# A change to a kernel

A Trainium2 kernel in raw Bass. Each change is traced through the code before it is run; then its result is given, and at the end why.

## The inputs

From the reference program:

~~~python
kernel_name = 'mk_macaron_d1_jaxref_r8_71fec9'
~~~

The reference program's inputs, by name, type and shape:

~~~text
L0_attn_x: float32 [4, 1024, 128]
L0_attn_norm1_scale: float32 [128]
L0_attn_norm2_scale: float32 [128]
L0_attn_Wq: float32 [128, 128]
L0_attn_bq: float32 [128]
L0_attn_Wk: float32 [128, 128]
L0_attn_bk: float32 [128]
L0_attn_Wv: float32 [128, 128]
L0_attn_bv: float32 [128]
L0_attn_Wg: float32 [128, 128]
L0_attn_bg: float32 [128]
L0_attn_Wo: float32 [128, 128]
L0_attn_bo: float32 [128]
L0_attn_router_W: float32 [128, 8]
L0_attn_router_b: float32 [8]
L0_attn_W1: float32 [8, 128, 512]
L0_attn_b1: float32 [8, 512]
L0_attn_W2: float32 [8, 512, 128]
L0_attn_b2: float32 [8, 128]
L0_ffn_router_w: float32 [16, 128]
L0_ffn_gate_up_w: float32 [16, 128, 256]
L0_ffn_down_w: float32 [16, 128, 128]
L0_ffn_shared_gate_w: float32 [256, 128]
L0_ffn_shared_up_w: float32 [256, 128]
L0_ffn_shared_down_w: float32 [128, 256]
~~~

## The kernel

This version passes the check below. Parts that the changes do not touch are left out, as marked.

~~~python
from contextlib import ExitStack
import numpy as np
import concourse.bass as bass
from concourse import mybir
P = 128
D = 128
BATCH = 4
SEQ_TILES = 8
TILES = BATCH * SEQ_TILES
TOKENS = TILES * P
LN_EPS = 1e-5
FFN_EXPERTS = 16
FFN_HID = 128
SHARED = 256
FFN_TILES = 2 * TOKENS // P + FFN_EXPERTS - 1
PAIRS = (FFN_TILES + 1) // 2
MOE_EXPERTS = 8
MOE_HID = 512
HID_CHUNKS = MOE_HID // P
CAPACITY = int(1.25 * (TOKENS / MOE_EXPERTS))
CAP_TILES = CAPACITY // P
MOE_TILES = MOE_EXPERTS * CAP_TILES
MOE_ROWS = MOE_TILES * P
assert CAP_TILES * P == CAPACITY
# ... lines 25 to 31 stand in the diff
DEN_EPS = 1e-6
F32 = mybir.dt.float32
BF16 = mybir.dt.bfloat16
F16 = mybir.dt.float16
I32 = mybir.dt.int32
ALU = mybir.AluOpType
ACT = mybir.ActivationFunctionType
AX = mybir.AxisListType.X
# ... lines 40 to 46 stand in the diff
for _name, _width in CONST_WIDTHS.items():
    CONST_AT[_name] = (_at, _at + _width)
    _at += _width
CONST_COLS = _at
CONST_FIRST = CONST_AT["restart"][0]
ID_SHIFT = TOKENS // 2
FAR = float(2 ** 20)
def constants():
    p = np.arange(P)
    c = {}
    c["ident"] = np.eye(P)
    c["headmask"] = (p[:, None] // DK == np.arange(D)[None] // DK)
    c["headcol"] = (p[:, None] // DK == np.arange(HEADS)[None])
    c["ones"] = np.ones((P, FFN_EXPERTS))
    c["rev"] = np.tile(FFN_EXPERTS - np.arange(FFN_EXPERTS), (P, 1))
# ... lines 62 to 67 stand in the diff
    angle = (np.arange(SEQ_TILES * P, dtype=np.float32)[:, None] * inv[None]).astype(np.float32)
    cos = np.cos(angle).reshape(SEQ_TILES, P, half).transpose(1, 0, 2)
    sin = np.sin(angle).reshape(SEQ_TILES, P, half).transpose(1, 0, 2)
    c["cos"] = np.concatenate([cos, cos], -1).reshape(P, -1)
    c["sin"] = np.concatenate([sin, -sin], -1).reshape(P, -1)
    c["minus_half"] = np.full((P, BATCH), -0.5)
    return np.concatenate([c[n].astype(np.float32) for n in CONST_WIDTHS], axis=1)
def constants16():
    p = np.arange(P)
    return np.concatenate([-1.0 * (p[:, None] >= p[None]), np.tile(p, (P, 1))], axis=1).astype(np.float16)
class Core:
    pass
class Linked:
    def __init__(self, eng, done):
        self.eng, self.done, self.n = eng, done, 0
    def __call__(self, ins):
        self.n += 1
        ins.then_inc(self.done, 1)
        self.eng.wait_ge(self.done, self.n)
class Scope:
    sems = []
    def __init__(self, nc, tag):
        self.nc, self.tag, self.stack = nc, tag, ExitStack()
# ... lines 91 to 94 left out
    def sb(self, name, shape, dt=F32):
        return self.stack.enter_context(self.nc.sbuf_tensor(f"{self.tag}_{name}", shape, dt))
    def ps(self, name, shape=(P, 512), dt=F32):
        return self.stack.enter_context(self.nc.psum_tensor(f"{self.tag}_{name}", list(shape), dt))
    def sem(self, name):
        Scope.sems.append(self.nc.alloc_semaphore(f"{self.tag}_{name}"))
        return Scope.sems[-1]
# ... lines 102 to 150 left out
        last = nc.vector.bn_stats(stats[:, b, :], x[:, b, :])
    link(last)
    for b in range(BATCH):
        last = nc.vector.bn_aggr(mean_var[:, b, :], stats[:, b, :])
    last.then_inc(ready, 1)
def top_two(nc, link, values, rev, one_hots, tops, scratch):
    same, first = scratch
# ... lines 158 to 163 left out
    for k in range(2):
        link(nc.vector.tensor_reduce(tops[k], values, axis=AX, op=ALU.max))
        link(nc.vector.tensor_tensor(same, values, by_row(tops[k]), ALU.is_equal))
        link(nc.vector.tensor_tensor(same, same, rank, ALU.mult))
        link(nc.vector.tensor_reduce(first, same, axis=AX, op=ALU.max))
        link(nc.vector.tensor_tensor(one_hots[k], rank, by_row(first), ALU.is_equal))
        if k == 0:
            link(nc.vector.scalar_tensor_tensor(values, one_hots[0], -1e30, values, ALU.mult, ALU.add))
class Returned:
    def __init__(self, s, rows, back_slot, gates):
        self.rows, self.back_slot, self.gates = rows, back_slot, gates
        self.got = [s.sb(f"back{k}", [P, 2, BATCH, D]) for k in range(2)]
        self.arrived = [s.sem(f"back_arrived{k}") for k in range(2)]
        self.started = 0
        self.used, self.half = s.sem("back_used"), s.sem("back_half")
    def gather_until(self, pool, count):
        for n in range(self.started, min(count, 2 * BATCH * SEQ_TILES)):
            j, (k, b) = n // (2 * BATCH), divmod(n % (2 * BATCH), BATCH)
            if j >= 2 and k == b == 0:
                pool.wait_ge(self.used, j - 1)
            t = SEQ_TILES * b + j
            pool.indirect_dma_start(
                out=self.got[j % 2][:, k, b, :], out_offset=None, in_=self.rows,
                in_offset=bass.IndirectOffsetOnAxis(ap=self.back_slot[:, k, t:t + 1], axis=0),
            ).then_inc(self.arrived[j % 2], 16)
        self.started = max(self.started, count)
    def add(self, nc, vec, x, j):
        vec.wait_ge(self.arrived[j % 2], 16 * 2 * BATCH * (j // 2 + 1))
        for k, done in enumerate((self.half, self.used)):
            for b in range(BATCH):
                t = SEQ_TILES * b + j
                last = nc.vector.scalar_tensor_tensor(
# ... lines 196 to 201 stand in the diff
            last = nc.tensor.matmul(down_ps[:, b * D:(b + 1) * D], hid[:, h, b * P:(b + 1) * P],
                                    core.shared_down[:, h, :], start=(h == 0), stop=(h == 1))
    return last
def ffn_front(nc, core, tag, combine=None, load=None):
    shared_steps = 0 if combine else SEQ_TILES - LATE
    lead = 1 if combine else 2
    choices_after = {2: (0, 2), 4: (2, 5), 6: (5, 7), 7: (7, 8)} if combine else {1: (0, 2), 3: (2, 4), 7: (4, 8)}
    with Scope(nc, tag) as s, nc.Block() as block:
# ... lines 210 to 218 left out
        same = s.sb("same", [P, BATCH, SEQ_TILES, FFN_EXPERTS])
        first = s.sb("first", [P, BATCH, SEQ_TILES])
        t_ps = [s.ps(f"t{k}") for k in range(2)]
        logits_ps, down_ps = s.ps("logits_ps"), s.ps("down_ps")
        gate_ps = [s.ps(f"gate_ps{k}") for k in range(2)]
        up_ps = [s.ps(f"up_ps{k}") for k in range(2)]
        stats_ready, rstd_ready, pool_step, vec_step = (s.sem(n) for n in ("stats_ready", "rstd_ready", "pool_step", "vec_step"))
        norm_ready, turned, turn_copied, logits_done, logits_read = (
            s.sem(n) for n in ("norm_ready", "turned", "turn_copied", "logits_done", "logits_read"))
# ... lines 228 to 240 stand in the diff
                sp.wait_ge(stored[k], 16 * (SEQ_TILES // 2))
        @block.gpsimd
        def _(pool):
# ... lines 244 to 252 stand in the diff
                    pool.wait_ge(norm_ready, j - 1)
                pool.tensor_tensor(rstd[j % 2][:], var_eps[:], core.c("minus_half"), ALU.pow).then_inc(rstd_ready, 1)
        @block.scalar
        def _(act):
            def copy_turned(j):
# ... lines 258 to 277 left out
        @block.vector
        def _(vec):
            link = Linked(vec, vec_step)
            vec.wait_ge(core.const_loaded, 16)
            def hidden(i, h):
# ... lines 283 to 286 left out
                nc.vector.tensor_tensor(hid[i % 2][:, h, :], gate[:, h, :], up_ps[h][:], ALU.mult).then_inc(hid_ready, 1)
# ... lines 288 to 299 left out
            def normalise(j):
                vec.wait_ge(rstd_ready, j + 1)
                if j >= 2:
                    vec.wait_ge(turned, j - 1)
                    vec.wait_ge(stored[j % 2], 16 * (j // 2))
# ... lines 305 to 332 left out
        def _(pe):
# ... lines 334 to 378 left out
def rank(nc, core, tag, pick, experts, tiles, capacity=None, load=None, late=()):
    cells = experts * TILES
    choices = 2 * TILES
    per_group = 8
    groups = choices // per_group
    pool_groups, act_groups = (1, 3, 6), (0, 2, 4, 5, 7)
    with Scope(nc, tag) as s, nc.Block() as block:
        both = s.sb("both", [P, experts, TILES], F16)
        upto = s.sb("upto", [P, experts, TILES])
        place = s.sb("place", [P, experts, TILES])
        work = s.sb("work", [P, experts, TILES])
        used_tiles, ends, base = (s.sb(n, [P, experts]) for n in ("used_tiles", "ends", "base"))
        rounded = s.sb("rounded", [P, experts], I32)
        picked = [s.sb(f"picked{k}", [P, TILES, experts]) for k in range(2)]
# ... lines 393 to 399 stand in the diff
        distance = [s.sb(f"distance{k}", [P, per_group, tiles], F16) for k in range(2)]
        minus_hi = s.sb("minus_hi", [P, choices])
# ... lines 402 to 407 stand in the diff
            up_ps, down_ps = [s.ps(f"up_ps{k}") for k in range(2)], s.ps("down_ps")
            up_done, hid_ready, down_done, x_updated = (s.sem(n) for n in ("up_done", "hid_ready", "down_done", "x_updated"))
        both_ready, counted, vec_step, hi_ready, lo_ready, hot_used, tokens_done = (
            s.sem(n) for n in ("both_ready", "counted", "vec_step", "hi_ready", "lo_ready", "hot_used", "tokens_done"))
        minus_hi_ready, act_step, act_hi_hot, pool_hi_hot = (s.sem(n) for n in ("minus_hi_ready", "act_step", "act_hi_hot", "pool_hi_hot"))
        whose_ready, whose_turned, tanh_done = (s.sem(n) for n in ("whose_ready", "whose_turned", "tanh_done"))
        by_expert = lambda ap: ap.rearrange("p t e -> p e t")
        flat = lambda ap: ap.rearrange("p e t -> p (e t)")
        @block.sync
        def _(sp):
            if load:
                load(sp)
        @block.scalar
        def _(act):
            if capacity is None:
                nc.scalar.activation(tanh[:], core.tops[:], ACT.Tanh, scale=0.5).then_inc(tanh_done, 1)
            act.wait_ge(core.rank_loaded, 16 * 2)
            act.wait_ge(minus_hi_ready, 1)
            for a, g in enumerate(act_groups):
                if a >= 2:
                    act.wait_ge(act_hi_hot, a - 1)
                for u in range(per_group):
                    n = g * per_group + u
                    last = nc.scalar.activation(distance[a % 2][:, u, :], core.const16[:, P:P + tiles], ACT.Abs, bias=minus_hi[:, n:n + 1])
                last.then_inc(act_step, 1)
                act.wait_ge(act_step, a + 1)
                nc.scalar.activation(hi_hot[g][:], distance[a % 2][:], ACT.Relu, scale=-1.0, bias=1.0).then_inc(act_hi_hot, 1)
        @block.gpsimd
        def _(pool):
            pool.wait_ge(place_ready, 1)
            pool.tensor_tensor(picked[1][:], pick[1], place[:].rearrange("p e t -> p t e"), ALU.mult).then_inc(pool_picked, 1)
            pool.wait_ge(hi_ready, 1)
            pool.wait_ge(core.rank_loaded, 16 * 2)
            for g in pool_groups:
                for u in range(per_group):
                    n = g * per_group + u
                    last = pool.tensor_scalar(hi_hot[g][:, u, :], core.const16[:, P:P + tiles], hi[:, n:n + 1], None, ALU.is_equal)
                last.then_inc(pool_hi_hot, 1)
        @block.vector
        def _(vec):
            link = Linked(vec, vec_step)
            def hidden(n):
                vec.wait_ge(up_done, n + 1)
                nc.vector.tensor_tensor(hid[:, n, :], core.late_gate[:, n, :], up_ps[n % 2][:], ALU.mult).then_inc(hid_ready, 1)
# ... lines 452 to 461 left out
            nc.vector.tensor_tensor(both[:], by_expert(pick[0]), by_expert(pick[1]), ALU.add).then_inc(both_ready, 1)
# ... lines 463 to 470 left out
            if capacity is None:
# ... lines 472 to 476 left out
                nc.vector.scalar_tensor_tensor(place[:], spread(base[:], TILES), float(P), place[:], ALU.mult, ALU.add).then_inc(place_ready, 1)
                vec.wait_ge(place_ready, 1)
                nc.vector.tensor_scalar(base[0:tiles, :], ends[0:tiles, :], core.c("part")[0:tiles, :], None,
                                        ALU.is_le, ALU.add, accum_out=whose[0:tiles, :]).then_inc(whose_ready, 1)
            else:
                link(nc.vector.tensor_scalar(work[:], place[:], float(capacity), FAR, ALU.is_ge, ALU.mult))
                link(nc.vector.tensor_tensor(place[:], place[:], work[:], ALU.add))
                nc.vector.tensor_tensor(place[:], place[:], spread(core.c("expert_base"), TILES), ALU.add).then_inc(place_ready, 1)
                vec.wait_ge(place_ready, 1)
            nc.vector.tensor_tensor(picked[0][:], pick[0], place[:].rearrange("p e t -> p t e"), ALU.mult).then_inc(picked_ready, 1)
            vec.wait_ge(picked_ready, 1)
            nc.vector.tensor_reduce(slot[:, 0, :], picked[0][:], axis=AX, op=ALU.add)
            vec.wait_ge(pool_picked, 1)
            link(nc.vector.tensor_reduce(slot[:, 1, :], picked[1][:], axis=AX, op=ALU.add))
            slots = slot[:].rearrange("p k t -> p (k t)")
# ... lines 492 to 494 left out
            nc.vector.tensor_copy(hi[:], hi_int[:]).then_inc(hi_ready, 1)
            nc.vector.tensor_scalar(minus_hi[:], hi_int[:], -1.0, None, ALU.mult).then_inc(minus_hi_ready, 1)
            link(nc.vector.tensor_copy(lo[:], lo_int[:]))
            for g in range(groups):
                if g >= 2:
                    vec.wait_ge(hot_used, g - 1)
                for u in range(per_group):
# ... lines 502 to 508 stand in the diff
                if 0 <= g - 3 and (g - 3) % 2 == 0 and (g - 3) // 2 < len(late):
                    update_x((g - 3) // 2)
            if capacity is None:
# ... lines 512 to 522 stand in the diff
                j, h = halves[n]
                if n >= 2:
                    pe.wait_ge(hid_ready, n - 1)
                nc.tensor.matmul(up_ps[n % 2][:], core.shared_up[:, h * P:(h + 1) * P], core.norm_t[:, j, :],
                                 start=True, stop=True).then_inc(up_done, 1)
# ... lines 528 to 531 left out
            if capacity is None:
                pe.wait_ge(whose_ready, 1)
                nc.tensor.matmul(whose_ps[0:1, 0:tiles], whose[0:tiles, :], core.c("ident")[0:tiles, 0:tiles],
# ... lines 535 to 537 left out
                up_of(1)
            for g in range(groups):
                pe.wait_ge(lo_ready, g + 1)
                for of, ready in ((pool_groups, pool_hi_hot), (act_groups, act_hi_hot)):
                    if g in of:
# ... lines 543 to 550 stand in the diff
                if g % 2 == 1 and g < 2 * len(late):
                    pe.wait_ge(hid_ready, g + 1)
                    if g >= 3:
                        pe.wait_ge(x_updated, g // 2)
                    shared_down_of(nc, core, hid[:, g - 1:g + 1, :], down_ps).then_inc(down_done, 1)
def ffn_experts(nc, core, tag, prepare=False):
    ring = 4
    width = lambda pair: min(2, FFN_TILES - 2 * pair)
    with Scope(nc, tag) as s, nc.Block() as block:
        rows = [s.sb(f"rows{k}", [P, 2, D]) for k in range(ring)]
# ... lines 561 to 565 left out
        t_ps = [s.ps(f"t_ps{k}") for k in range(2)]
        gu_ps = [s.ps(f"gu_ps{k}", [P, 2, 2 * FFN_HID]) for k in range(2)]
        ht_ps = [s.ps(f"ht_ps{k}") for k in range(2)]
        out_ps = [s.ps(f"out_ps{k}") for k in range(2)]
        arrived = [s.sem(f"arrived{k}") for k in range(ring)]
        stored = [s.sem(f"stored{k}") for k in range(2)]
        turned, turn_copied, gu_done, silu_done, hid_ready = (
            s.sem(n) for n in ("turned", "turn_copied", "gu_done", "silu_done", "hid_ready"))
        hid_turned, hid_copied, out_done, out_copied = (
            s.sem(n) for n in ("hid_turned", "hid_copied", "out_done", "out_copied"))
        stores = core.ffn_out_rows.rearrange("(a p) d -> p a d", p=P)
        if prepare:
            rest = s.sb("rest", [1, BIAS_COLS])
            bias_parts = s.sb("bias_parts", [1, 3, BIAS_COLS], BF16)
            split_step, bias_split, bias_stored = s.sem("split_step"), s.sem("bias_split"), s.sem("bias_stored")
        @block.gpsimd
        def _(pool):
            for i in range(PAIRS):
                if i >= ring:
                    pool.wait_ge(turned, i - ring + 1)
                for h in range(width(i)):
                    tile = 2 * i + h
                    pool.indirect_dma_start(
                        out=rows[i % ring][:, h, :], out_offset=None, in_=core.norm_rows,
                        in_offset=bass.IndirectOffsetOnAxis(ap=core.gather_id[:, tile:tile + 1], axis=0),
                    ).then_inc(arrived[i % ring], 16)
        @block.tensor
        def _(pe):
            expert = {}
            pe.wait_ge(core.experts_loaded, 16 * 2)
            for i in range(PAIRS + 3):
                if i < PAIRS:
                    pe.wait_ge(arrived[i % ring], 32 * (i // ring) + 16 * width(i))
# ... lines 599 to 618 left out
                if 0 <= q < PAIRS:
                    pe.wait_ge(hid_copied, q + 1)
                    if q >= 2:
                        pe.wait_ge(out_copied, q - 1)
# ... lines 623 to 627 left out
        def _(act):
            for i in range(PAIRS + 3):
                if i < PAIRS:
                    act.wait_ge(turned, i + 1)
                    if i >= 2:
                        act.wait_ge(gu_done, i - 1)
                    nc.scalar.activation(rows_t[i % 2][:, 0:width(i) * P], t_ps[i % 2][:, 0:width(i) * P], ACT.Copy).then_inc(turn_copied, 1)
                q = i - 1
                if 0 <= q < PAIRS:
                    act.wait_ge(gu_done, q + 1)
                    if q >= 2:
                        act.wait_ge(hid_ready, q - 1)
                    nc.scalar.activation(gate[q % 2][:, 0:width(q), :], gu_ps[q % 2][:, 0:width(q), 0:FFN_HID], ACT.Silu).then_inc(silu_done, 1)
                q = i - 3
                if 0 <= q < PAIRS:
                    act.wait_ge(out_done, q + 1)
                    if q >= 2:
                        act.wait_ge(stored[q % 2], 16 * (q // 2))
                    nc.scalar.activation(out[q % 2][:, 0:width(q), :], out_ps[q % 2][:, 0:width(q) * P].rearrange("p (h d) -> p h d", d=D),
                                         ACT.Copy).then_inc(out_copied, 1)
        @block.vector
        def _(vec):
# ... lines 650 to 657 left out
            for i in range(PAIRS + 2):
                q = i - 1
                if 0 <= q < PAIRS:
# ... lines 661 to 663 left out
                    nc.vector.tensor_tensor(hid[q % 2][:, 0:width(q), :], gate[q % 2][:, 0:width(q), :],
                                            gu_ps[q % 2][:, 0:width(q), FFN_HID:], ALU.mult).then_inc(hid_ready, 1)
# ... lines 666 to 669 left out
                        vec.wait_ge(out_done, q - 1)
                    nc.vector.tensor_copy(hid_t[q % 2][:, 0:width(q) * P], ht_ps[q % 2][:, 0:width(q) * P]).then_inc(hid_copied, 1)
        @block.sync
        def _(sp):
            if prepare:
# ... lines 675 to 682 stand in the diff
            for k in range(2):
                sp.wait_ge(stored[k], 16 * (PAIRS // 2))
class Ring:
    def __init__(self, s, name, plan):
        self.banks = [s.ps(f"{name}{k}") for k in range(2)]
        self.filled = [s.sem(f"{name}_filled{k}") for k in range(2)]
        self.emptied = [s.sem(f"{name}_emptied{k}") for k in range(2)]
        self.at = {use: divmod(n, 2) for n, use in enumerate(plan)}
# ... lines 691 to 706 left out
def attention(nc, core, tag, combine):
    S = SEQ_TILES
# ... lines 709 to 716 left out
    with Scope(nc, tag) as s, nc.Block() as block:
        back = Returned(s, *combine)
# ... lines 719 to 745 left out
        same = s.sb("same", [P, BATCH, S, MOE_EXPERTS])
# ... lines 747 to 750 left out
        ring = Ring(s, "ring", plan())
# ... lines 752 to 758 left out
        sig = {n: s.sem(n) for n in names}
        r2_stored = [s.sem(f"r2_stored{k}") for k in range(2)]
        rows = core.moe_rows.rearrange("(b j p) d -> j p b d", p=P, j=S)
# ... lines 762 to 765 left out
        def _(sp):
            for j in range(S):
                sp.wait_ge(sig["r2_ready"], j + 1)
                sp.dma_start(rows[j], r2[j % 2][:]).then_inc(r2_stored[j % 2], 16)
            for k in range(2):
                sp.wait_ge(r2_stored[k], 16 * (S // 2))
        @block.gpsimd
        def _(pool):
            link = Linked(pool, sig["pool_step"])
            half = core.c("minus_half")
            for i in range(first, end):
                j = i - 3
                if within(j):
# ... lines 779 to 782 left out
                    pool.tensor_tensor(rms2[:], mean_sq2[:], half, ALU.pow).then_inc(sig["rms2_ready"], 1)
                j = i + 2
                if within(j):
# ... lines 786 to 793 left out
                    pool.tensor_tensor(offset[j % 2][:], neg_mean[:], rms1[j % 2][:], ALU.mult).then_inc(sig["rms1_ready"], 1)
# ... lines 795 to 800 left out
        def _(act):
# ... lines 802 to 881 left out
        def _(vec):
# ... lines 883 to 889 left out
            def rotary(i, q):
# ... lines 891 to 896 left out
                nc.vector.tensor_tensor(two(sin_part), by_head, sin_of(i), ALU.mult).then_inc(sig["qk_read"], 1)
# ... lines 898 to 994 left out
        def _(pe):
# ... lines 996 to 1026 left out
            def project(j, q, bank, at, done, read):
# ... lines 1028 to 1036 left out
                last.then_inc(done, 1)
# ... lines 1038 to 1041 left out
            for i in range(first, end):
# ... lines 1043 to 1072 left out
                if within(i - 3):
                    ring.await_emptied(pe, "r2_t", i - 3)
                    ring.claim(pe, "logits", i - 3)
                    for b in range(BATCH):
                        last = nc.tensor.matmul(ring.bank("logits", i - 3)[:, b * MOE_EXPERTS:(b + 1) * MOE_EXPERTS],
# ... lines 1078 to 1087 left out
def moe_experts(nc, core, tag):
    half = CAPACITY // 2
    assert MOE_EXPERTS == SEQ_TILES
    split = 3
    parts = ((0, split), (split, CAP_TILES))
    with Scope(nc, tag) as s, nc.Block() as block:
        rows = [s.sb(f"rows{k}", [P, CAP_TILES, D]) for k in range(2)]
        rows_t = [s.sb(f"rows_t{k}", [P, CAPACITY]) for k in range(2)]
        hid = [s.sb(f"hid{k}", [P, HID_CHUNKS, CAPACITY]) for k in range(2)]
        out = [s.sb(f"out{k}", [P, CAP_TILES, D]) for k in range(2)]
        t_ps = [s.ps(f"t_ps{k}") for k in range(2)]
        hid_ps = [s.ps(f"hid_ps{k}") for k in range(4)]
        out_ps = [s.ps(f"out_ps{k}") for k in range(2)]
        arrived = [[s.sem(f"arrived{k}_{part}") for part in range(2)] for k in range(2)]
# ... lines 1102 to 1113 stand in the diff
                    n = e * CAP_TILES + t
                    pool.indirect_dma_start(
# ... lines 1116 to 1121 stand in the diff
                for k, (lo, hi) in enumerate(parts):
                    pe.wait_ge(arrived[e % 2][k], 16 * (hi - lo) * (e // 2 + 1))
                    if e >= 1:
                        pe.wait_ge(turn_copied, 2 * (e - 1) + k + 1)
                    for t in range(lo, hi):
                        last = nc.tensor.transpose(t_ps[k][:, (t - lo) * P:(t - lo + 1) * P], rows[e % 2][:, t, :], core.c("ident"))
                    last.then_inc(turned, 1)
            pe.wait_ge(core.moe_loaded, 16 * (1 + 2 * MOE_EXPERTS))
            turn(0)
            for e in range(MOE_EXPERTS):
                for u, (c, h) in enumerate(units):
# ... lines 1133 to 1136 left out
                    nc.tensor.matmul(hid_ps[n % 4][:, 0:half], core.w1[:, e, c * P:(c + 1) * P],
                                     rows_t[e % 2][:, h * half:(h + 1) * half], start=True, stop=True).then_inc(hid_done, 1)
                if e + 1 < MOE_EXPERTS:
                    turn(e + 1)
                pe.wait_ge(gelu_done, len(units) * (e + 1))
                for k, (lo, hi) in enumerate(parts):
                    if e >= 1:
                        pe.wait_ge(out_copied, 2 * (e - 1) + k + 1)
                    for t in range(lo, hi):
                        dst = out_ps[k][:, (t - lo) * D:(t - lo + 1) * D]
# ... lines 1147 to 1151 left out
        @block.scalar
        def _(act):
            act.wait_ge(core.moe_loaded, 16 * (1 + 2 * MOE_EXPERTS))
            for e in range(MOE_EXPERTS):
                for u, (c, h) in enumerate(units):
                    n = len(units) * e + u
                    act.wait_ge(hid_done, n + 1)
                    if u == 0 and e >= 2:
                        act.wait_ge(out_done, 2 * (e - 1))
                    bias = e * HID_CHUNKS + c
                    nc.scalar.activation(hid[e % 2][:, c, h * half:(h + 1) * half], hid_ps[n % 4][:, 0:half], ACT.Gelu,
                                         bias=core.b1[:, bias:bias + 1]).then_inc(gelu_done, 1)
        @block.vector
        def _(vec):
            def copy_turned(e):
                for k, (lo, hi) in enumerate(parts):
                    vec.wait_ge(turned, 2 * e + k + 1)
                    if e >= 2 and k == 0:
                        vec.wait_ge(hid_done, len(units) * (e - 1))
                    nc.vector.tensor_scalar(rows_t[e % 2][:, lo * P:hi * P], t_ps[k][:, 0:(hi - lo) * P], core.norm2[:], None, ALU.mult
                                            ).then_inc(turn_copied, 1)
            copy_turned(0)
            for e in range(MOE_EXPERTS):
                nc.vector.tensor_tensor(core.x[:, :, e, :], core.x[:, :, e, :], core.a1[:, :, e, :], ALU.add)
                if e + 1 < MOE_EXPERTS:
                    copy_turned(e + 1)
# ... lines 1178 to 1193 stand in the diff
        back = Returned(s, *combine)
        gate = s.sb("gate", [P, 2, BATCH * P])
        hid = [s.sb(f"hid{k}", [P, 2, BATCH * P]) for k in range(2)]
        gate_ps = [s.ps(f"gate_ps{k}") for k in range(2)]
        up_ps = [s.ps(f"up_ps{k}") for k in range(2)]
        down_ps = [s.ps(f"down_ps{k}") for k in range(2)]
        gate_done, up_done, silu_done, hid_ready, down_done, shared_added = (
            s.sem(n) for n in ("gate_done", "up_done", "silu_done", "hid_ready", "down_done", "shared_added"))
        out_stored = core.out_stored
        @block.gpsimd
        def _(pool):
            back.gather_until(pool, 2 * BATCH * SEQ_TILES)
        @block.scalar
        def _(act):
            for j in range(SEQ_TILES):
                for h in range(2):
                    act.wait_ge(gate_done, 2 * j + h + 1)
                    if j >= 1:
                        act.wait_ge(hid_ready, 2 * (j - 1) + h + 1)
                    nc.scalar.activation(gate[:, h, :], gate_ps[h][:], ACT.Silu).then_inc(silu_done, 1)
        @block.vector
        def _(vec):
            def hidden(j):
                for h in range(2):
                    vec.wait_ge(silu_done, 2 * j + h + 1)
                    vec.wait_ge(up_done, 2 * j + h + 1)
                    if h == 0 and j >= 2:
                        vec.wait_ge(down_done, j - 1)
                    nc.vector.tensor_tensor(hid[j % 2][:, h, :], gate[:, h, :], up_ps[h][:], ALU.mult).then_inc(hid_ready, 1)
            hidden(0)
            for j in range(SEQ_TILES):
                if j + 1 < SEQ_TILES:
                    hidden(j + 1)
                xj = core.x[:, :, j, :]
                vec.wait_ge(down_done, j + 1)
                nc.vector.scalar_tensor_tensor(
                    xj, down_ps[j % 2][:].rearrange("p (b d) -> p b d", d=D), 0.5, xj, ALU.mult, ALU.add
                ).then_inc(shared_added, 1)
                vec.wait_ge(shared_added, j + 1)
                back.add(nc, vec, xj, j)
        @block.tensor
        def _(pe):
            for i in range(SEQ_TILES + 1):
                for h in range(2 if i < SEQ_TILES else 0):
                    if i >= 1:
                        pe.wait_ge(silu_done, 2 * (i - 1) + h + 1)
                    nc.tensor.matmul(gate_ps[h][:], core.shared_gate[:, h * P:(h + 1) * P], core.norm_t[:, i, :],
                                     start=True, stop=True).then_inc(gate_done, 1)
                    if i >= 1:
                        pe.wait_ge(hid_ready, 2 * (i - 1) + h + 1)
                    nc.tensor.matmul(up_ps[h][:], core.shared_up[:, h * P:(h + 1) * P], core.norm_t[:, i, :],
                                     start=True, stop=True).then_inc(up_done, 1)
                q = i - 1
                if q >= 0:
                    pe.wait_ge(hid_ready, 2 * q + 2)
                    if q >= 2:
                        pe.wait_ge(shared_added, q - 1)
                    shared_down_of(nc, core, hid[q % 2], down_ps[q % 2]).then_inc(down_done, 1)
        @block.sync
        def _(sp):
            for j in range(SEQ_TILES):
                sp.wait_ge(back.used, j + 1)
                sp.dma_start(out_steps[j], core.x[:, :, j, :]).then_inc(out_stored, 16)
            sp.wait_ge(out_stored, 16 * SEQ_TILES)
def allocate(nc, stack):
    core = Core()
    def sb(name, shape, dt=F32):
        return stack.enter_context(nc.sbuf_tensor(f"core_{name}", shape, dt))
    core.x = sb("x", [P, BATCH, SEQ_TILES, D])
    core.a1 = sb("a1", [P, BATCH, SEQ_TILES, D])
    core.norm_t = core.a1[:].rearrange("p b j d -> p (b j d)").rearrange("p (j n) -> p j n", j=SEQ_TILES)
    core.const = sb("const", [P, CONST_COLS])
    core.gate_up = sb("gate_up", [P, FFN_EXPERTS, 2 * FFN_HID])
    core.down = sb("down", [P, FFN_EXPERTS, D])
    core.ffn_router = sb("ffn_router", [P, FFN_EXPERTS])
    core.shared_gate = sb("shared_gate", [P, SHARED])
    core.shared_up = sb("shared_up", [P, SHARED])
    core.shared_down = sb("shared_down", [P, 2, D])
    core.qkvg = sb("qkvg", [P, 4, D])
    core.wo = sb("wo", [P, D])
    core.norm1 = sb("norm1", [P, 1])
    core.norm2 = sb("norm2", [P, 1])
    core.moe_router = sb("moe_router", [P, MOE_EXPERTS])
    core.router_bias = sb("router_bias", [P, MOE_EXPERTS])
    core.b1 = sb("b1", [P, MOE_EXPERTS * HID_CHUNKS])
    core.w1 = sb("w1", [P, MOE_EXPERTS, MOE_HID])
    core.w2 = sb("w2", [P, MOE_EXPERTS, HID_CHUNKS, D])
    core.bias_row = sb("bias_row", [1, BIAS_COLS])
    core.bias3 = sb("bias3", [3, BIAS_COLS], BF16)
    core.const16 = sb("const16", [P, 2 * P], F16)
    core.zero = sb("zero", [P, D])
    core.ones16 = sb("ones16", [P, P], F16)
    core.ones_bf = sb("ones_bf", [3, P], BF16)
    core.pick_all = stack.enter_context(nc.sbuf_tensor("core_pick", [P, 2, TILES * FFN_EXPERTS], F32))
    core.late_gate = sb("late_gate", [P, 2 * LATE, BATCH * P])
    core.tops = sb("tops", [P, 2, TILES])
    core.logits = sb("logits", [P, TILES, MOE_EXPERTS])
    core.gates = sb("gates", [P, 2, TILES])
# ... lines 1292 to 1297 stand in the diff
    core.c = lambda name: core.const[:, CONST_AT[name][0]:CONST_AT[name][1]]
# ... lines 1299 to 1305 stand in the diff
    core.x_loaded = [sem(f"x_loaded{j}") for j in range(SEQ_TILES)]
    core.const_loaded, core.shared_loaded, core.rank_loaded = sem("const_loaded"), sem("shared_loaded"), sem("rank_loaded")
    core.experts_loaded, core.bias_loaded = sem("experts_loaded"), sem("bias_loaded")
    core.attention_loaded, core.moe_loaded = sem("attention_loaded"), sem("moe_loaded")
    core.out_stored = sem("out_stored")
def build(nc, w, x, out):
    Scope.sems = []
    with ExitStack() as stack:
# ... lines 1314 to 1320 stand in the diff
        ffn_experts(nc, core, "ffn1", prepare=True)
        free_semaphores(nc)
        attention(nc, core, "attn", ffn_back)
        rank(nc, core, "rank2", core.moe_pick, MOE_EXPERTS, MOE_TILES, CAPACITY)
        moe_experts(nc, core, "moe")
        ffn_front(nc, core, "front3", moe_back)
# ... lines 1327 to 1336 left out
def host_arrays(inputs):
    arrays = {"x": np.ascontiguousarray(inputs["L0_attn_x"]), "const": constants(), "const16": constants16()}
    for name, given in PLAIN.items():
        arrays[name] = np.ascontiguousarray(inputs[f"L0_attn_{given}"])
    b1 = arrays["b1"].reshape(MOE_EXPERTS * HID_CHUNKS, P)
    arrays["b1"] = np.ascontiguousarray(b1.T)
    for name, given in FFN_PLAIN.items():
        arrays[name] = np.ascontiguousarray(inputs[f"L0_ffn_{given}"])
    for name, given in FFN_TURNED.items():
        arrays[name] = np.ascontiguousarray(np.asarray(inputs[f"L0_ffn_{given}"]).T)
    return arrays
def kernel(**inputs):
# ... lines 1349 to 1357 left out
    got = run_bass_kernel_spmd(nc, [{f"in_{name}": a for name, a in arrays.items()}], core_ids=[0])
    return got.results[0]["result"]
~~~

## The check

Each version is built for the chip and then run in the instruction-level simulator with its race detector on. The run must end, and the outputs must be finite and agree with the reference within bounds. A version can fail by a data race, a semaphore race, a deadlock, NaN or inf, wrong values, a read of memory that it has not written, or a refusal by the build. The simulator fills memory that was never written with NaN and refuses most reads of bytes that still belong to an earlier tile.

## Change 1, to the kernel above

~~~diff
--- before.py
+++ after.py
@@ -25,7 +25,6 @@
 HEADS = 16
 DK = D // HEADS
 CHUNK = 64
-FRONT_AHEAD = 6
 LATE = 2
 ATTENTION_AHEAD = (3, 5, 5, 7, 8, 8, 8, 8)
 BIAS_COLS = 5 * D + MOE_EXPERTS * D
@@ -40,7 +39,7 @@
 CONST_WIDTHS = dict(
     ident=P, rev=FFN_EXPERTS, minus_half=BATCH,
     restart=FFN_EXPERTS * TILES, token_id=TILES, part=1, ones=FFN_EXPERTS,
-    expert_base=MOE_EXPERTS, headmask=D, headcol=HEADS, cos=SEQ_TILES * DK, sin=SEQ_TILES * DK,
+    expert_base=MOE_EXPERTS, token_code=TILES, empty_row=1, headmask=D, headcol=HEADS, cos=SEQ_TILES * DK, sin=SEQ_TILES * DK,
 )
 CONST_AT = {}
 _at = 0
@@ -62,6 +61,9 @@
     c["restart"] = np.tile((np.arange(FFN_EXPERTS * TILES) % TILES) != 0, (P, 1))
     c["token_id"] = P * np.arange(TILES)[None] + p[:, None] - ID_SHIFT
     c["part"] = p[:, None]
+    token = P * np.arange(TILES)[None] + p[:, None]
+    c["token_code"] = token - ID_SHIFT + (token >= ID_SHIFT)
+    c["empty_row"] = 2 * TOKENS + p[:, None] - ID_SHIFT
     c["expert_base"] = np.tile(CAPACITY * np.arange(MOE_EXPERTS), (P, 1))
     half = DK // 2
     inv = (1.0 / 10000.0 ** (np.arange(half, dtype=np.float32) / half)).astype(np.float32)
@@ -196,6 +198,27 @@
                     x[:, b, :], self.got[j % 2][:, k, b, :], self.gates[:, k, t:t + 1], x[:, b, :], ALU.mult, ALU.add)
             last.then_inc(done, 1)
             vec.wait_ge(done, j + 1)
+class PairRows:
+    def __init__(self, s, rows, gates, depth):
+        self.steps = rows[0:2 * TOKENS, :].rearrange("(k b j p) d -> j p (k b) d", p=P, j=SEQ_TILES, k=2)
+        self.gates, self.depth = gates, depth
+        self.got = [s.sb(f"pair{k}", [P, 2, BATCH, D]) for k in range(depth)]
+        self.arrived = [s.sem(f"pair_arrived{k}") for k in range(depth)]
+        self.used, self.half = s.sem("pair_used"), s.sem("pair_half")
+    def load(self, sp, j):
+        if j >= self.depth:
+            sp.wait_ge(self.used, j - self.depth + 1)
+        sp.dma_start(self.got[j % self.depth][:].rearrange("p k b d -> p (k b) d"), self.steps[j]
+                     ).then_inc(self.arrived[j % self.depth], 16)
+    def add(self, nc, vec, x, j):
+        vec.wait_ge(self.arrived[j % self.depth], 16 * (j // self.depth + 1))
+        for k, done in enumerate((self.half, self.used)):
+            for b in range(BATCH):
+                t = SEQ_TILES * b + j
+                last = nc.vector.scalar_tensor_tensor(
+                    x[:, b, :], self.got[j % self.depth][:, k, b, :], self.gates[:, k, t:t + 1], x[:, b, :], ALU.mult, ALU.add)
+            last.then_inc(done, 1)
+            vec.wait_ge(done, j + 1)
 def shared_down_of(nc, core, hid, down_ps):
     for b in range(BATCH):
         for h in range(2):
@@ -228,13 +251,18 @@
         gate_done, up_done, silu_done, hid_ready, down_done, x_updated = (
             s.sem(n) for n in ("gate_done", "up_done", "silu_done", "hid_ready", "down_done", "x_updated"))
         stored = [s.sem(f"stored{k}") for k in range(2)]
-        back = Returned(s, *combine) if combine else None
+        back = PairRows(s, *combine, depth=4) if combine else None
         rows = core.norm_rows.rearrange("(b j p) d -> j p b d", p=P, j=SEQ_TILES)
         @block.sync
         def _(sp):
             if load:
                 load(sp)
+            if back:
+                for j in range(back.depth):
+                    back.load(sp, j)
             for j in range(SEQ_TILES):
+                if back and 1 <= j <= SEQ_TILES - back.depth:
+                    back.load(sp, j + back.depth - 1)
                 sp.wait_ge(norm_ready, j + 1)
                 sp.dma_start(rows[j], norm[j % 2][:]).then_inc(stored[j % 2], 16)
             for k in range(2):
@@ -244,9 +272,6 @@
             link = Linked(pool, pool_step)
             pool.wait_ge(core.const_loaded, 16)
             for j in range(SEQ_TILES):
-                if back:
-                    ahead = FRONT_AHEAD if j < SEQ_TILES - 2 else 2 * BATCH
-                    back.gather_until(pool, 2 * BATCH * (j + 1) + ahead)
                 pool.wait_ge(stats_ready, j + 1)
                 link(pool.tensor_scalar(var_eps[:], mean_var[j % 2][:, :, 1], LN_EPS, None, ALU.add))
                 if j >= 2:
@@ -393,7 +418,7 @@
         place_ready, picked_ready, pool_picked = s.sem("place_ready"), s.sem("picked_ready"), s.sem("pool_picked")
         slot = s.sb("slot", [P, 2, TILES])
         slot_int, hi_int, lo_int = (s.sb(n, [P, choices], I32) for n in ("slot_int", "hi_int", "lo_int"))
-        clamped = s.sb("clamped", [P, 2, TILES])
+        second, taken, beyond, target = (s.sb(n, [P, tiles]) for n in ("second", "taken", "beyond", "target"))
         hi, lo = s.sb("hi", [P, choices]), s.sb("lo", [P, choices])
         lo_hot = [s.sb(f"lo_hot{k}", [P, per_group, P], F16) for k in range(2)]
         hi_hot = [s.sb(f"hi_hot{g}", [P, per_group, tiles], F16) for g in range(groups)]
@@ -402,6 +427,8 @@
         whose = s.sb("whose", [P, 1])
         tanh = s.sb("tanh", [P, 2, TILES])
         behind_ps, total_ps, token_ps, whose_ps = (s.ps(n) for n in ("behind_ps", "total_ps", "token_ps", "whose_ps"))
+        second_ps = s.ps("second_ps") if capacity else None
+        code = core.c("token_code" if capacity else "token_id")
         if late:
             halves = [(j, h) for j in late for h in range(2)]
             hid = s.sb("hid", [P, len(halves), BATCH * P])
@@ -502,7 +529,7 @@
                     n = g * per_group + u
                     last = nc.vector.tensor_scalar(
                         lo_hot[g % 2][:, u, :], core.const16[:, P:], lo[:, n:n + 1],
-                        core.c("token_id")[:, n % TILES:n % TILES + 1], ALU.is_equal, ALU.mult)
+                        code[:, n % TILES:n % TILES + 1], ALU.is_equal, ALU.mult)
                 last.then_inc(lo_ready, 1)
                 if g < 2 * len(late):
                     hidden(g)
@@ -512,11 +539,19 @@
                 nc.vector.tensor_copy(core.back_slot[:], slot[:])
                 vec.wait_ge(whose_turned, 1)
                 nc.vector.tensor_scalar(core.expert_ids[:], whose_ps[0:1, 0:tiles], float(experts - 1), None, ALU.min)
+            vec.wait_ge(tokens_done, 1)
+            if capacity is None:
+                nc.vector.tensor_scalar(core.gather_id[:, 0:tiles], token_ps[:, 0:tiles], float(ID_SHIFT), None, ALU.add)
             else:
-                link(nc.vector.tensor_scalar(clamped[:], slot[:], float(experts * capacity), None, ALU.min))
-                nc.vector.tensor_copy(core.back_slot[:], clamped[:])
-            vec.wait_ge(tokens_done, 1)
-            nc.vector.tensor_scalar(core.gather_id[:, 0:tiles], token_ps[:, 0:tiles], float(ID_SHIFT), None, ALU.add)
+                link(nc.vector.tensor_copy(second[:], second_ps[:, 0:tiles]))
+                link(nc.vector.tensor_tensor(taken[:], second[:], token_ps[:, 0:tiles], ALU.add))
+                link(nc.vector.tensor_scalar(beyond[:], taken[:], 0.0, -1.0, ALU.is_gt, ALU.mult))
+                link(nc.vector.scalar_tensor_tensor(target[:], taken[:], float(ID_SHIFT), beyond[:], ALU.add, ALU.add))
+                nc.vector.tensor_copy(core.gather_id[:, 0:tiles], target[:])
+                nc.vector.tensor_scalar(second[:], second[:], 0.0, float(TOKENS), ALU.not_equal, ALU.mult)
+                link(nc.vector.tensor_scalar(taken[:], taken[:], 0.0, core.c("empty_row")[:, 0:1], ALU.is_equal, ALU.mult))
+                link(nc.vector.tensor_tensor(target[:], target[:], second[:], ALU.add))
+                nc.vector.tensor_tensor(core.scatter_id[:, 0:tiles], target[:], taken[:], ALU.add)
         @block.tensor
         def _(pe):
             def up_of(n):
@@ -543,8 +578,10 @@
                         pe.wait_ge(ready, of.index(g) + 1)
                 for u in range(per_group):
                     n = g * per_group + u
-                    last = nc.tensor.matmul(token_ps[:, 0:tiles], lo_hot[g % 2][:, u, :], hi_hot[g][:, u, :],
-                                            start=(n == 0), stop=(n == choices - 1))
+                    of_second = capacity is not None and n >= TILES
+                    last = nc.tensor.matmul((second_ps if of_second else token_ps)[:, 0:tiles], lo_hot[g % 2][:, u, :], hi_hot[g][:, u, :],
+                                            start=(n == 0 or (of_second and n == TILES)),
+                                            stop=(n == choices - 1 or (capacity is not None and n == TILES - 1)))
                 last.then_inc(tokens_done if g == groups - 1 else hot_used, 1)
                 if g + 2 < 2 * len(late):
                     up_of(g + 2)
@@ -675,8 +712,10 @@
                 sp.wait_ge(bias_split, 1)
                 for k in range(3):
                     sp.dma_start(core.bias3[k:k + 1, :], bias_parts[:, k, :]).then_inc(bias_stored, 16)
-                sp.dma_start(core.moe_out_rows[MOE_ROWS:MOE_ROWS + P, :], core.zero[:]).then_inc(bias_stored, 16)
-                sp.wait_ge(bias_stored, 16 * 4)
+                for k in range(4):
+                    sp.dma_start(core.moe_pairs[k * TOKENS // 2:(k + 1) * TOKENS // 2, :].rearrange("(a p) d -> p a d", p=P),
+                                 core.zero[:].unsqueeze(1).to_broadcast([P, TILES // 2, D])).then_inc(bias_stored, 16)
+                sp.wait_ge(bias_stored, 16 * 7)
             for q in range(PAIRS):
                 sp.wait_ge(out_copied, q + 1)
                 sp.dma_start(stores[:, 2 * q:2 * q + width(q), :], out[q % 2][:, 0:width(q), :]).then_inc(stored[q % 2], 16)
@@ -1102,12 +1141,11 @@
         stored = [s.sem(f"stored{k}") for k in range(2)]
         turned, turn_copied, hid_done, gelu_done, out_done, out_copied = (
             s.sem(n) for n in ("turned", "turn_copied", "hid_done", "gelu_done", "out_done", "out_copied"))
-        stores = core.moe_out_rows[0:MOE_ROWS, :].rearrange("(e t p) d -> e p t d", p=P, t=CAP_TILES)
         units = [(c, h) for h in range(2) for c in range(HID_CHUNKS)]
         assert half <= split * P
         @block.gpsimd
         def _(pool):
-            for e in range(MOE_EXPERTS):
+            def gather(e):
                 if e >= 2:
                     pool.wait_ge(turned, 2 * (e - 1))
                 for t in range(CAP_TILES):
@@ -1116,6 +1154,23 @@
                         out=rows[e % 2][:, t, :], out_offset=None, in_=core.moe_rows,
                         in_offset=bass.IndirectOffsetOnAxis(ap=core.gather_id[:, n:n + 1], axis=0),
                     ).then_inc(arrived[e % 2][int(t >= split)], 16)
+            def scatter(e):
+                for k, (lo, hi) in enumerate(parts):
+                    pool.wait_ge(out_copied, 2 * e + k + 1)
+                    for t in range(lo, hi):
+                        n = e * CAP_TILES + t
+                        pool.indirect_dma_start(
+                            out=core.moe_pairs, out_offset=bass.IndirectOffsetOnAxis(ap=core.scatter_id[:, n:n + 1], axis=0),
+                            in_=out[e % 2][:, t, :], in_offset=None,
+                        ).then_inc(stored[e % 2], 16)
+            gather(0)
+            gather(1)
+            for e in range(MOE_EXPERTS):
+                if e + 2 < MOE_EXPERTS:
+                    gather(e + 2)
+                scatter(e)
+            for k in range(2):
+                pool.wait_ge(stored[k], 16 * CAP_TILES * (MOE_EXPERTS // 2))
         @block.tensor
         def _(pe):
             def turn(e):
@@ -1178,16 +1233,9 @@
                 for k, (lo, hi) in enumerate(parts):
                     vec.wait_ge(out_done, 2 * e + k + 1)
                     if k == 0 and e >= 2:
-                        vec.wait_ge(stored[e % 2], 16 * (e // 2))
+                        vec.wait_ge(stored[e % 2], 16 * CAP_TILES * (e // 2))
                     nc.vector.tensor_copy(out[e % 2][:, lo:hi, :], out_ps[k][:, 0:(hi - lo) * D].rearrange("p (t d) -> p t d", d=D)
                                           ).then_inc(out_copied, 1)
-        @block.sync
-        def _(sp):
-            for e in range(MOE_EXPERTS):
-                sp.wait_ge(out_copied, 2 * e + 2)
-                sp.dma_start(stores[e], out[e % 2][:]).then_inc(stored[e % 2], 16)
-            for k in range(2):
-                sp.wait_ge(stored[k], 16 * (MOE_EXPERTS // 2))
 def ffn_last(nc, core, tag, combine, out):
     out_steps = out.rearrange("b (j p) d -> j p b d", p=P)
     with Scope(nc, tag) as s, nc.Block() as block:
@@ -1292,6 +1340,7 @@
     core.moe_gates = sb("moe_gates", [P, 2, TILES])
     core.back_slot = sb("back_slot", [P, 2, TILES], I32)
     core.gather_id = sb("gather_id", [P, 2 * PAIRS], I32)
+    core.scatter_id = sb("scatter_id", [P, MOE_TILES], I32)
     core.expert_ids = sb("expert_ids", [1, 2 * PAIRS], I32)
     core.pick = [core.pick_all[:, k, :].rearrange("p (t e) -> p t e", e=FFN_EXPERTS) for k in range(2)]
     core.moe_pick = [core.pick_all[:, k, 0:TILES * MOE_EXPERTS].rearrange("p (t e) -> p t e", e=MOE_EXPERTS) for k in range(2)]
@@ -1299,7 +1348,7 @@
     core.norm_rows = nc.dram_tensor("norm_rows", [TOKENS, D], F32, kind="Internal").ap()
     core.ffn_out_rows = nc.dram_tensor("ffn_out_rows", [FFN_TILES * P, D], F32, kind="Internal").ap()
     core.moe_rows = nc.dram_tensor("moe_rows", [TOKENS, D], F32, kind="Internal").ap()
-    core.moe_out_rows = nc.dram_tensor("moe_out_rows", [MOE_ROWS + P, D], F32, kind="Internal").ap()
+    core.moe_pairs = nc.dram_tensor("moe_pairs", [2 * TOKENS + P, D], F32, kind="Internal").ap()
     return core
 def add_semaphores(nc, core, stack):
     sem = lambda name: stack.enter_context(nc.semaphore(f"core_{name}"))
@@ -1314,7 +1363,7 @@
         core = allocate(nc, stack)
         add_semaphores(nc, core, stack)
         ffn_back = (core.ffn_out_rows, core.back_slot, core.gates)
-        moe_back = (core.moe_out_rows, core.back_slot, core.moe_gates)
+        moe_back = (core.moe_pairs, core.moe_gates)
         ffn_front(nc, core, "front1", load=lambda sp: load_first(sp, core, w, x))
         rank(nc, core, "rank1", core.pick, FFN_EXPERTS, 2 * PAIRS, load=lambda sp: load_rest(sp, core, w),
              late=range(SEQ_TILES - LATE, SEQ_TILES))
~~~

### Trace

1. Hunks in order.
   - `FRONT_AHEAD` goes.
   - `token_code` (32 columns) and `empty_row` (1) join the constants.
   - Class `PairRows` is added: `pair{k}` buffers, `pair_arrived{k}`, `pair_used`, `pair_half`.
   - In `ffn_front`, `back` becomes `PairRows` with depth 4, loaded by sync. The pool gathers go.
   - `rank`: `clamped` goes; `second`, `taken`, `beyond`, `target` and bank `second_ps` come; the codes change; `scatter_id` is produced; `back_slot` is no longer written under a capacity.
   - `ffn_experts` zeroes `moe_pairs` with four DMAs; the wait becomes 16*7.
   - `moe_experts`: pool scatters rows; the sync store block goes; `stored` counts 16 per tile.
   - `allocate` and `build`: `scatter_id`, `moe_pairs` of 8320 rows, a two-part `moe_back`.

2. Constants. TOKENS is 4096 and ID_SHIFT 2048. `token - ID_SHIFT + (token >= ID_SHIFT)` gives -2048..-1 for tokens 0..2047 and 1..2048 for 2048..4095. Is each code exact in the F16 `lo_hot`? Integers up to 2048 in magnitude are, and zero never occurs. The array shapes (128,32) and (128,1) match the widths. Both names come after `restart`, the start of the later constant section. Its load lines are left out.

3. PSUM in `rank`. rank2 has four old banks plus `second_ps`, so 5 of 8. rank1 gets `None` and keeps 4+2+1=7. With a capacity, n=0 starts `token_ps` and n=31 stops it; n=32 starts `second_ps` and n=63 stops it. The two groups are in different banks, so neither start clears the other's bits. Without a capacity, `of_second` is False and the flags are the old ones. `tokens_done` sits on n=63, and the Trainium skill's TensorE page says matmuls complete in program order, so both banks are final after the wait.

4. Arithmetic, on four cells.
   - First choice of token 0: second=0, taken=-2048, beyond=0, target=0; scatter 0.
   - First choice of token 2048: taken=1, beyond=-1, target=2048; scatter 2048.
   - Second choice of token 4095: second=2048, taken=2048, target=4095; 4095+4096=8191.
   - Empty cell at partition p: target=2048, second term 0, taken term 8192+p-2048; scatter 8192+p, at most 8319 of 8320 rows. Its gather reads row 2048, a written row.
   
   A dropped choice has FAR in its slot, matches no tile one-hot, and leaves its pair row at zero.

5. Ordering of those Vector instructions. `second` is copied with a link, then `taken`, `beyond` and `target` are each linked. The `gather_id` copy and the in-place `second` update are unlinked. Can `target` be overwritten under the copy, or `second` be read stale? The next instruction is `link(... taken ...)`, which comes after both on this strictly FIFO engine, and its completion is waited for before `target` plus `second`. `taken` itself had its last earlier reader linked. Each tensor operation has at most one PSUM input. The immediate beside a `[P, 1]` pointer is a legal scalar pair. Outputs are whole numbers below 8320 into I32. This chain holds.

6. Zero prefill. `k * TOKENS // 2` starts at 0, 2048, 4096, 6144; each DMA covers 2048 rows as [128,16,128], the shape broadcast from `core.zero`. Increments are 3+4=7 DMAs, 112, matching `16 * 7`. `core.zero` was already the source of the removed store at this point. The scatter comes several blocks later, after that full-count wait. All rows 0..8191 are written before front3; rows 8192 up are never read.

7. Pool order in `moe_experts`. CAP_TILES is 5, parts (0,3),(3,5). Gathers 0 and 1 issue at once. At e=0 `gather(2)` waits `turned` 2, from turn(0), then `scatter(0)` waits `out_copied` 1 and 2. At e=1 `gather(3)` waits 4, from turn(1), which TensorE issues before expert 0's down product. In general `gather(e+2)` waits for turn(e+1), issued by TensorE before its output of expert e. Does turn(e+1) need a later scatter? It needs `turn_copied` for e, and `copy_turned(e)` follows the output copy of e-2, which needs only scatter(e-4). That scatter is already issued. At the last trips e=6 and e=7 no gather remains. No cycle.

8. `stored` values. The output copy for e=2 waits `16 * 5 * 1` = 80, exactly expert 0's five scatters; expert 2's increments cannot start before that copy. For e=7 it waits 240 on `stored[1]`. The final wait is 320=16*5*4 per semaphore. The removed sync block's final waits are replaced by these, so `out` and DRAM are settled before the block ends.

9. Scatter destinations. Can two unordered DMAs name the same row? Pair rows occur once each. Within a DMA the spare rows differ by partition. Across DMAs, two tiles both empty at partition p write row 8192+p with no wait between neighbouring scatters. This needs underfull experts: 8192 choices over eight experts average 1024 against a capacity of 640, so empties should be rare, and an expert short by under 128 empties only its last tile. It remains possible with skewed routing, or if the destination is judged as the whole tensor. Nothing printed settles either condition.

10. `PairRows` reads. Row (k b j p) equals k*4096+b*1024+j*128+p, matching tile t=8b+j and the gates column. The k stride is four b strides, so (k b) merges. Sync issues loads 0..3, then store 0, then load 4 at j=1 after `pair_used` 1, up to load 7 at j=4 after `pair_used` 4. Each reuse of slot j%4 waits for add(j-4); the arrival wait 32 for j=4 cannot be met early, since load 4 starts only after add(0).

11. Could sync stall the stores? `normalise(2)` needs store 0, issued before load 4. Add(0) needs only load 0. Load 7 waits for add(3), which with lead 1 sits around `normalise(2)`; store 3 is issued just before load 7. The exact Vector loop is left out, but lead 1 leaves room. The new buffers are 4 of 4 KiB in place of 2 of 8 KiB: `[P, 2, BATCH, D]` F32 is 4096 bytes.

12. Correction to step 11: the old buffers have that same 4096-byte shape, so the growth is 8 KiB. Core tensors sum to roughly 124 KiB and this scope to about 24, well below the usable 208 KiB.

13. Weighing. No certain fault appears in values, counts, space or waits. The riskiest new access is the unordered scatter into `moe_pairs`; the unique (choice, token) rows of step 4 close it for all full cells, and only spare rows leave a possible race. The forecast is a pass.

Verdict before the run: it passes the check (chance of passing: 76 in 100).

### Result

The version failed with a data race.

~~~text
RaceCondition: Single-core race (core 0)
WRITE(moe_pairs) without proper synchronization with prior op WRITE(moe_pairs) that updates moe_stored1 to 128, but this WRITE only waited on moe_stored1 >= 80. Both are SDMA packets (numbered per (queue, engine) ring, over the whole run, in the order their producers registered them): prior is packet #190 on SWDGE queue 0 (qPoolDynamic) engine 0; current is packet #191 on SWDGE queue 0 (qPoolDynamic) engine 0: same ring (engine 0), but no packet from #190 up to (not including) #191 carries DMB or WB, and a bit on the later packet itself orders nothing before it. Remedy: DMB or WB on the earlie [cut]
Prior Instruction I-6632 :  PL DMACopy out=[dt.float32@moe_pairs_set:[[128, 8320], [1, 128]]] in=[dt.float32@moe_out1_set+256:[[640, 128], [1, 128]], dt.int32@core_scatter_id_set+17:[[40, 128], [1, 1]], R[Pool_last_index_6630]] queue=qPoolDynamic mode=Copy oob_is_err=True cce_op=AluOpType.bypass single_packet=False ant_dge_precooked=False  update:S[moe_stored1]+=16
Current Instruction I-6636 :  PL DMACopy out=[dt.float32@moe_pairs_set:[[128, 8320], [1, 128]]] in=[dt.float32@moe_out1_set+384:[[640, 128], [1, 128]], dt.int32@core_scatter_id_set+18:[[40, 128], [1, 1]], R[Pool_last_index_6634]] queue=qPoolDynamic mode=Copy oob_is_err=True cce_op=AluOpType.bypass single_packet=False ant_dge_precooked=False  update:S[moe_stored1]+=16
~~~

## Trying a fix

Step 9 found this fault. I-6632 is tile 17 of expert 3, I-6636 tile 18; `moe_stored1` 80 counts only expert 1. Their spare cells likely share row 8192+p, with no write ordering. The message's remedy is cut. Each empty cell needs its own row.

~~~diff
--- before.py
+++ after.py
@@ -40,5 +40,5 @@
     ident=P, rev=FFN_EXPERTS, minus_half=BATCH,
     restart=FFN_EXPERTS * TILES, token_id=TILES, part=1, ones=FFN_EXPERTS,
-    expert_base=MOE_EXPERTS, token_code=TILES, empty_row=1, headmask=D, headcol=HEADS, cos=SEQ_TILES * DK, sin=SEQ_TILES * DK,
+    expert_base=MOE_EXPERTS, token_code=TILES, empty_row=MOE_TILES, headmask=D, headcol=HEADS, cos=SEQ_TILES * DK, sin=SEQ_TILES * DK,
 )
 CONST_AT = {}
@@ -64,5 +64,5 @@
     token = P * np.arange(TILES)[None] + p[:, None]
     c["token_code"] = token - ID_SHIFT + (token >= ID_SHIFT)
-    c["empty_row"] = 2 * TOKENS + p[:, None] - ID_SHIFT
+    c["empty_row"] = 2 * TOKENS + P * np.arange(MOE_TILES)[None] + p[:, None] - ID_SHIFT
     c["expert_base"] = np.tile(CAPACITY * np.arange(MOE_EXPERTS), (P, 1))
     half = DK // 2
@@ -550,5 +550,5 @@
                 nc.vector.tensor_copy(core.gather_id[:, 0:tiles], target[:])
                 nc.vector.tensor_scalar(second[:], second[:], 0.0, float(TOKENS), ALU.not_equal, ALU.mult)
-                link(nc.vector.tensor_scalar(taken[:], taken[:], 0.0, core.c("empty_row")[:, 0:1], ALU.is_equal, ALU.mult))
+                link(nc.vector.scalar_tensor_tensor(taken[:], taken[:], 0.0, core.c("empty_row"), ALU.is_equal, ALU.mult))
                 link(nc.vector.tensor_tensor(target[:], target[:], second[:], ALU.add))
                 nc.vector.tensor_tensor(core.scatter_id[:, 0:tiles], target[:], taken[:], ALU.add)
@@ -1349,5 +1349,5 @@
     core.ffn_out_rows = nc.dram_tensor("ffn_out_rows", [FFN_TILES * P, D], F32, kind="Internal").ap()
     core.moe_rows = nc.dram_tensor("moe_rows", [TOKENS, D], F32, kind="Internal").ap()
-    core.moe_pairs = nc.dram_tensor("moe_pairs", [2 * TOKENS + P, D], F32, kind="Internal").ap()
+    core.moe_pairs = nc.dram_tensor("moe_pairs", [2 * TOKENS + MOE_ROWS, D], F32, kind="Internal").ap()
     return core
 def add_semaphores(nc, core, stack):
~~~

An empty cell of tile n at partition p now goes to row 8192+128n+p, at most 13311 of 13312, so no two scatters share a row. The sums stay exact in fp32. The constants grow by 39 columns, 156 bytes per partition. Every semaphore count stays. The remaining risks are a detector that judges the whole tensor, which the unflagged earlier scatters speak against, and the final front, which the failed run never reached. Chance of passing: 83 in 100.

The patched version passed the check.

The run confirms that spare rows of their own remove the race; since the scatters still name all of `moe_pairs`, the detector does not need whole-tensor order. It also took the final front to a correct end in the simulator, though the patched version was not run on a chip. This cures the fault without a new wait or a lost overlap, and costs 4992 more DRAM rows and 39 constant columns. No other printed place needs mending.

## Why change 1 failed

The rule comes from the Trainium skill's DMA page: writes of two DMAs are unordered, even on one ring, unless the later waits for the earlier's semaphore. Before the change, the sync stores wrote disjoint ranges of `moe_out_rows`, so their targets never depended on routing.

A chip would likely give the same output either way: `PairRows` reads only `rows[0:2 * TOKENS, :]`, and these are plain writes to rows nobody reads.

The trace in hindsight. Step 9 found the pair of writes, then discounted it. It assumed from "average 1024 against a capacity of 640" that "empties should be rare". A mean over eight experts does not bound any one of them, and no printed line forces a minimum load. Tiles 17 and 18 are the third and fourth tiles of expert 3, so a spare cell in tile 17 means that this expert received fewer than 384 rows. The printed `empty_row`, without a tile term, and `scatter`, without a wait on `stored` between tiles, already showed that passing the check hung on routing.

Step 13 then claimed "No certain fault appears" and treated a data-dependent race as improbable instead of asking whether every expert must fill all five of its tiles. Step 9's remark that a slightly short expert "empties only its last tile" is no protection: the last tiles of two neighbouring experts, both empty at partition p, name the same row, and `scatter(e + 1)` does not wait for expert e's `stored`.

Step 9's other worry, that the destination might be judged as the whole tensor, is answered by the patched version. The counts in step 8 stand, as do step 7's for `gather(2)` and `gather(3)`. Its general sentence is off by one: `gather(e + 2)` waits for `turned` at 2(e+1), which is turn(e), not turn(e+1). That wait is weaker, so the conclusion of no cycle stands.

To carry over. When padding cells of an indirect scatter are given dump rows, check that those rows differ across all DMAs in flight together, not just within one DMA; an average load per expert does not prove that padding is absent.
